# A change to a kernel

A Trainium2 kernel in Tile for eight cores. Each change is traced through the code before it is run; then its result is given, and at the end why.

## The inputs

From the reference program:

~~~python
kernel_name = 'mk_recurrent_d1_jaxref_r4_e9a0b2'
~~~

The reference program's inputs, by name, type and shape, before any split over the cores:

~~~text
L0_attn_x: bfloat16 [4, 1024, 256]
L0_attn_W_in: bfloat16 [8, 1024, 256]
L0_attn_conv_w: bfloat16 [8, 512, 4]
L0_attn_conv_b: bfloat16 [8, 512]
L0_attn_W_x: bfloat16 [8, 48, 512]
L0_attn_W_dt: bfloat16 [8, 512, 16]
L0_attn_b_dt: bfloat16 [8, 512]
L0_attn_A_log: bfloat16 [8, 512, 16]
L0_attn_D_par: bfloat16 [8, 512]
L0_attn_W_out: bfloat16 [8, 256, 512]
L0_ffn_Wr: bfloat16 [256, 8]
L0_ffn_W1: bfloat16 [8, 256, 1024]
L0_ffn_b1: bfloat16 [8, 1024]
L0_ffn_W2: bfloat16 [8, 1024, 256]
L0_ffn_b2: bfloat16 [8, 256]
~~~

## The kernel

This version passes the check below.

~~~python
from collections import deque
from contextlib import ExitStack
from concourse import mybir, bass
from concourse.libnrt import get_dma_mask_from_physical, logical_to_physical_core_id, PhysicalAddress
from concourse.masks import make_identity
BF = mybir.dt.bfloat16
F = mybir.dt.float32
ACT = mybir.ActivationFunctionType
OP = mybir.AluOpType
POOL = mybir.EngineType.Pool
DEPTH, T, TC, NCH = 8, 1024, 512, 2
NS = 16
FMAX = 3.4028234663852886e38
LIM = 1048576.0
XLIM = 1e24
MANUAL = {mybir.EngineType.Activation, mybir.EngineType.PE, mybir.EngineType.DVE}
def input_shard_spec():
    row = ("core_a", "core_b")
    return {
        "L0_attn_x": (row, None, None),
        "L0_attn_conv_w": (None, "hbm", None),
        "L0_attn_conv_b": (None, "hbm"),
        "L0_attn_W_dt": (None, "hbm", None),
        "L0_attn_b_dt": (None, "hbm"),
        "L0_attn_A_log": (None, "hbm", None),
        "L0_attn_D_par": (None, "hbm"),
    }
def kernel(tc, ins, outs):
    nc = tc.nc
    V, S, G, PE, SY = nc.vector, nc.scalar, nc.gpsimd, nc.tensor, nc.sync
    I = {k[3:]: v for k, v in ins.items()}
    I = {k.replace("attn_", "").replace("ffn_", ""): v for k, v in I.items()}
    out = outs[0]
    hs = SY.partition_id() % 2
    hv = V.partition_id() % 2
    with ExitStack() as st:
        cst = st.enter_context(tc.sbuf_pool(name="cst", bufs=1))
        dram = st.enter_context(tc.tile_pool(name="dr", bufs=1, space=bass.MemoryType.DRAM))
        ps = st.enter_context(tc.psum_pool(name="ps", bufs=3))
        psb = st.enter_context(tc.psum_pool(name="psb", bufs=3))
        psy = st.enter_context(tc.psum_pool(name="psy", bufs=1))
        def cl_tile(shape, dt, name):
            return ps.tile(shape, dt, name=name, tag="cl")
        idb = cst.tile([128, 128], BF, name="idb")
        make_identity(nc, idb[:])
        idf = cst.tile([128, 128], F, name="idf")
        make_identity(nc, idf[:])
        onec = cst.tile([128, 1], BF, name="onec")
        V.memset(onec[:], 1.0)
        ones = cst.tile([1, 128], BF, name="ones")
        V.memset(ones[:], 1.0)
        pown = cst.tile([1, NCH, TC], F, name="pown")
        ppar = cst.tile([1, NCH, TC], F, name="ppar")
        x32 = cst.tile([128, 2, T], F, name="x32")
        xb = cst.tile([128, 2, 3 + T], BF, name="xb")
        xto = cst.tile([128, 4, 256], BF, name="xto")
        gate = cst.tile([128, 4, 256], BF, name="gate")
        acc = cst.tile([128, 4, 256], F, name="acc")
        xob = cst.tile([128, 2, 4, 128], BF, name="xob")
        oh = cst.tile([128, 4, 8], F, name="oh")
        b1c = cst.tile([128, 8, 8], F, name="b1c")
        ur = cst.tile([128, NCH, 2, TC], BF, name="ur")
        yr = cst.tile([128, NCH, 2, TC], BF, name="yr")
        dB_d = [dram.tile([128 * 8193], BF, name=f"dB_d{i}") for i in range(2)]
        C_d = [dram.tile([16, TC], BF, name=f"C_d{i}") for i in range(2)]
        every = cst.tile([128, 8, 512], BF, name="every")
        every0 = dram.tile([8, 128, 512], BF, name="every0")
        def full(d, r):
            return d[0:128 * r].rearrange("(k r) -> k r", r=r)
        def diag(d, r):
            return d[:].rearrange("(k r) -> k r", r=r + 1)[:, 0:r].rearrange("k (n m) -> k n m", m=128)[:, :, 0]
        rt = st.enter_context(tc.sbuf_pool(name="rt", bufs=1))
        wt = st.enter_context(tc.sbuf_pool(name="wt", bufs=2))
        w1p = st.enter_context(tc.sbuf_pool(name="w1p", bufs=1))
        wt3 = st.enter_context(tc.sbuf_pool(name="wt3", bufs=3))
        cc = st.enter_context(tc.collective(replica_groups=[list(range(8))], shared_outs=[ur[:], yr[:], every[:], every0[:], ppar[:]], sems=8))
        def exchange(dst, src, sem):
            for arm in tc.SwitchCoreId([POOL], n=128):
                pd = logical_to_physical_core_id(arm.logical ^ 1, 0, trn_type="TRN2")
                mask = get_dma_mask_from_physical(arm.pa.phys, pd)
                pa = PhysicalAddress.from_phys(pd)
                cc.remote_dma(dst, src, remote_sem=sem, pid=pa.pnc, routing_id=pa.rid, dma_engine_mask=mask)
            cc.wait_inc(sem, bin(mask).count("1"), acquire=[dst])
        def prep_load(l):
            wi = w1p.tile([128, 4, 256], BF, name="wi")
            for j in range(2):
                SY.dma_start(wi[:, j, :], I["W_in"][l, bass.ds(hs * 256 + j * 128, 128), :])
                SY.dma_start(wi[:, 2 + j, :], I["W_in"][l, bass.ds(hs * 256 + 512 + j * 128, 128), :])
            cw = w1p.tile([128, 2, 4], BF, name="cw")
            SY.dma_start(cw[:], I["conv_w"][l].rearrange("(b p) r -> p b r", p=128))
            al = w1p.tile([128, 2, 16], BF, name="al")
            SY.dma_start(al[:], I["A_log"][l].rearrange("(b p) r -> p b r", p=128))
            vec = w1p.tile([128, 3, 2], BF, name="vec")
            for j, nm in enumerate(("conv_b", "b_dt", "D_par")):
                SY.dma_start(vec[:, j, :], I[nm][l].rearrange("(b p) -> p b", p=128))
            wd = w1p.tile([128, 2, 16], BF, name="wd")
            SY.dma_start(wd[:], I["W_dt"][l].rearrange("(b p) r -> p b r", p=128))
            wo = w1p.tile([128, 2, 2, 256], BF, name="wo")
            wx = w1p.tile([48, 2, 256], BF, name="wx")
            for s in range(2):
                off = hs * 256 if s == 0 else hs * (-256) + 256
                SY.dma_start(wx[:, s, :], I["W_x"][l, :, bass.ds(off, 256)])
                for db in range(2):
                    SY.dma_start(wo[:, db, s, :], I["W_out"][l, db * 128:(db + 1) * 128, bass.ds(off, 256)])
            return wi, cw, al, vec, wd, wo, wx
        def prep(l, W, loads):
            wi, cw, al, vec, wd, wo, wx = loads
            bias = wt.tile([128, 2, 2], F, name="bias")
            G.tensor_copy(bias[:], vec[:, 0:2, :])
            W["bias"] = bias
            dcw = w1p.tile([128, 8, 128], BF, name="dcw")
            for b in range(2):
                G.tensor_tensor(dcw[:, 4 * b:4 * b + 4], idb[:].unsqueeze(1).to_broadcast([128, 4, 128]), cw[:, b, :].unsqueeze(2).to_broadcast([128, 4, 128]), OP.mult)
            A = wt.tile([128, 2, NS], F, name="A")
            S.activation(A[:], al[:], ACT.Exp)
            G.tensor_scalar(A[:], A[:], -1.0, None, OP.mult)
            W["A"] = A
            dD = wt3.tile([128, 2, 128], BF, name="dD")
            G.tensor_tensor(dD[:], idb[:].unsqueeze(1).to_broadcast([128, 2, 128]), vec[:, 2, :].unsqueeze(2).to_broadcast([128, 2, 128]), OP.mult)
            W["dD"] = dD
            yield 1
            wxt = wt.tile([128, 4, 49], BF, name="wxt")
            V.memset(wxt[:, :, 48:49], 1.0)
            p = cl_tile([128, 4, 48], BF, "p_wx")
            for q in range(4):
                PE.transpose(p[:, q, :], wx[:, q // 2, (q % 2) * 128:(q % 2 + 1) * 128], idb[0:48, 0:48])
            S.activation(wxt[:, :, 0:48], p[:], ACT.Copy)
            W["wxt"] = wxt
            yield 1
            wdt = wt.tile([16, 2, 128], BF, name="wdt")
            p = cl_tile([16, 2, 128], BF, "p_wd")
            for cb in range(2):
                PE.transpose(p[:, cb, :], wd[:, cb, :], idb[:])
            S.activation(wdt[:], p[:], ACT.Copy)
            W["wdt"] = wdt
            yield 1
            wz = wt.tile([128, 2, 2, 128], BF, name="wz")
            p = cl_tile([128, 2, 2, 128], BF, "p_wz")
            for db in range(2):
                for cb in range(2):
                    PE.transpose(p[:, db, cb, :], wi[:, 2 + cb, db * 128:(db + 1) * 128], idb[:])
            S.activation(wz[:], p[:], ACT.Copy)
            W["wz"] = wz
            yield 1
            wk = wt.tile([128, 2, 2, 4, 128], BF, name="wk")
            for db in range(2):
                for cb in range(2):
                    p = cl_tile([128, 4, 128], F, "p_wk")
                    for k in range(4):
                        PE.matmul(p[:, k, :], wi[:, cb, db * 128:(db + 1) * 128], dcw[:, cb * 4 + k, :], start=True, stop=True)
                    S.activation(wk[:, db, cb], p[:], ACT.Copy)
                    yield 1
            W["wk"] = wk
            wot = wt3.tile([128, 4, 2, 128], BF, name="wot")
            p = cl_tile([128, 4, 2, 128], BF, "p_wo")
            for q in range(4):
                for db in range(2):
                    PE.transpose(p[:, q, db, :], wo[:, db, q // 2, (q % 2) * 128:(q % 2 + 1) * 128], idb[:])
                if q == 1:
                    yield 1
            S.activation(wot[:], p[:], ACT.Copy)
            W["wot"] = wot
            yield 1
        def router():
            xo32 = rt.tile([128, 2, 4, 128], F, name="xo32")
            for db in range(2):
                V.tensor_copy(xo32[:, db].rearrange("p (c b) k -> p c b k", b=2), x32[:, db, :].rearrange("p (c h k b) -> p c h b k", h=2, k=128, b=2)[:, :, bass.ds(hv, 1), :, :].squeeze(2))
            G.tensor_copy(xob[:], xo32[:])
            wr32 = rt.tile([128, 2, 8], F, name="wr32")
            V.tensor_copy(wr32[:], wr[:])
            pl = cl_tile([128, 4, 8], F, "pl")
            for c in range(4):
                for db in range(2):
                    PE.matmul(pl[:, c, :], xo32[:, db, c, :], wr32[:, db, :], start=(db == 0), stop=(db == 1))
            lg = rt.tile([128, 4, 8], F, name="lg")
            V.tensor_copy(lg[:], pl[:])
            mx = rt.tile([128, 4], F, name="mx")
            V.reduce_max(mx[:], lg[:], axis=mybir.AxisListType.X)
            mxb = mx[:].unsqueeze(2).to_broadcast([128, 4, 8])
            yield 1
            sh = rt.tile([128, 4, 8], F, name="sh")
            V.tensor_tensor(sh[:], lg[:], mxb, OP.subtract)
            S.activation(sh[:], sh[:], ACT.Exp)
            sm = rt.tile([128, 4], F, name="sm")
            V.reduce_sum(sm[:], sh[:], axis=mybir.AxisListType.X)
            pm = rt.tile([128, 4], F, name="pm")
            V.reciprocal(pm[:], sm[:])
            rank = rt.tile([128, 4, 8], F, name="rank")
            for e in range(8):
                V.memset(rank[:, :, e], float(8 - e))
            V.tensor_tensor(oh[:], lg[:], mxb, OP.is_ge)
            V.tensor_tensor(oh[:], oh[:], rank[:], OP.mult)
            V.reduce_max(mx[:], oh[:], axis=mybir.AxisListType.X)
            V.tensor_tensor(oh[:], oh[:], mxb, OP.is_equal)
            V.tensor_tensor(oh[:], oh[:], pm[:].unsqueeze(2).to_broadcast([128, 4, 8]), OP.mult)
            yield 1
            pb = cl_tile([128, 8, 8], BF, "pb")
            for fb in range(8):
                PE.transpose(pb[:, fb, :], b1r[:, fb * 128:(fb + 1) * 128], idb[0:8, 0:8])
            V.tensor_copy(b1c[:], pb[:])
            yield 1
        with ExitStack() as s1:
            p1 = s1.enter_context(tc.sbuf_pool(name="p1", bufs=1))
            xt = p1.tile([128, 8, 256], BF, name="xt")
            for q in range(2):
                SY.dma_start(xt[:, 4 * q:4 * q + 4, :], I["x"][0].rearrange("(t p) d -> p t d", p=128)[:, 4 * q:4 * q + 4, :])
            loads0 = prep_load(0)
            for c in range(NCH):
                SY.dma_start(xto[:, 2 * c:2 * c + 2, :], I["x"][0, bass.ds(hs * 256 + c * TC, 256), :].rearrange("(p b) d -> p b d", b=2))
            wr = rt.tile([128, 2, 8], BF, name="wr")
            SY.dma_start(wr[:], I["Wr"][:, :].rearrange("(b p) e -> p b e", p=128))
            b1r = rt.tile([8, 1024], BF, name="b1r")
            SY.dma_start(b1r[:], I["b1"][:, :])
            z = p1.tile([128, 4096], BF, name="zeros")
            G.memset(z[:], 0.0)
            for d in dB_d:
                for hh in range(2):
                    SY.dma_start(full(d, 8192)[:, hh * 4096:(hh + 1) * 4096], z[:])
            st6 = p1.tile([128, 8, 6], F, name="st6")
            mv = p1.tile([128, 8, 2], F, name="mv")
            for t in range(8):
                V.bn_stats(st6[:, t, :], xt[:, t, :])
                V.bn_aggr(mv[:, t, :], st6[:, t, :])
            rstd = p1.tile([128, 8], F, name="rstd")
            V.tensor_scalar(rstd[:], mv[:, :, 1], 1e-5, None, OP.add)
            S.activation(rstd[:], rstd[:], ACT.Ln)
            S.activation(rstd[:], rstd[:], ACT.Exp, scale=-0.5)
            xn = p1.tile([128, 8, 256], F, name="xn")
            for t in range(8):
                V.tensor_scalar(xn[:, t, :], xt[:, t, :], mv[:, t, 0:1], rstd[:, t:t + 1], OP.subtract, OP.mult)
            V.memset(xb[:, :, 0:3], 0.0)
            for q in range(2):
                for db in range(2):
                    pt = cl_tile([128, 512], F, "pt")
                    for j in range(4):
                        PE.transpose(pt[:, j * 128:(j + 1) * 128], xn[:, 4 * q + j, db * 128:(db + 1) * 128], idf[:])
                    S.activation(xb[:, db, 3 + q * 512:3 + (q + 1) * 512], pt[:], ACT.Copy)
                    V.tensor_copy(x32[:, db, q * 512:(q + 1) * 512], pt[:])
            Ws = {0: {}}
            for _ in prep(0, Ws[0], loads0):
                pass
        apool = st.enter_context(tc.sbuf_pool(name="apool", bufs=7))
        hpool = st.enter_context(tc.sbuf_pool(name="hpool", bufs=7))
        ctp = st.enter_context(tc.sbuf_pool(name="ctp", bufs=5))
        qp = st.enter_context(tc.sbuf_pool(name="qp", bufs=3))
        cl = st.enter_context(tc.sbuf_pool(name="cl", bufs=2))
        c1 = st.enter_context(tc.sbuf_pool(name="c1", bufs=1))
        def pre(l, c, W, R):
            i = l * NCH + c
            t0 = c * TC
            R["W"] = W
            u = cl.tile([128, 2, TC], BF, name="u")
            px = [cl_tile([128, TC], F, f"px{cb}") for cb in range(2)]
            for db in range(2):
                for cb in range(2):
                    for k in range(4):
                        PE.matmul(px[cb][:], W["wk"][:, db, cb, k, :], xb[:, db, t0 + k:t0 + k + TC], start=(k == 0 and db == 0), stop=(k == 3 and db == 1))
                    if db == 0 or cb == 0:
                        yield 1
            zs = cl.tile([128, 2, TC], BF, name="zs")
            pz = [cl_tile([128, TC], F, f"pz{cb}") for cb in range(2)]
            for cb in range(2):
                S.activation(u[:, cb], px[cb][:], ACT.Silu, bias=W["bias"][:, 0, cb:cb + 1])
            hold[0] = 1
            for cb in range(2):
                for db in range(2):
                    PE.matmul(pz[cb][:], W["wz"][:, db, cb, :], xb[:, db, 3 + t0:3 + t0 + TC], start=(db == 0), stop=(db == 1))
                if cb == 0:
                    yield 3
            for cb in range(2):
                S.activation(zs[:, cb], pz[cb][:], ACT.Silu)
            hold[0] = 0
            yield 2
            V.tensor_scalar(u[:], u[:], LIM, None, OP.min)
            exchange(ur[:, c], u[:], cc.sems[c])
            R["u"], R["zs"] = u, zs
            yield 6
            us = [u[:, 0, :], u[:, 1, :], ur[:, c, 0, :], ur[:, c, 1, :]]
            pd = cl_tile([49, TC], F, "pd")
            for q in range(4):
                PE.matmul(pd[:], W["wxt"][:, q, :], us[q], start=(q == 0), stop=(q == 3))
            xd = cl.tile([49, TC], BF, name="xd")
            R["xd"] = xd
            pbt = cl_tile([128, 4, NS], F, "pbt")
            for kb in range(4):
                for q in range(4):
                    PE.matmul(pbt[:, kb, :], us[q][:, kb * 128:(kb + 1) * 128], W["wxt"][:, q, 16:32], start=(q == 0), stop=(q == 3))
                if kb == 1:
                    yield 1
            V.tensor_scalar(xd[:], pd[:], LIM, -LIM, OP.min, OP.max)
            cd, dd = C_d[i % 2], dB_d[i % 2]
            SY.dma_start(cd[:], xd[32:48, :])
            yield 1
            bt = c1.tile([128, 4, NS], BF, name="bt")
            V.tensor_scalar(bt[:], pbt[:], LIM, -LIM, OP.min, OP.max)
            SY.dma_start(diag(dd, 8192), bt[:].rearrange("p b n -> p (b n)"))
            dl = cl.tile([128, 2, TC], BF, name="dl")
            pdt = [cl_tile([128, TC], F, f"pdt{cb}") for cb in range(2)]
            for cb in range(2):
                PE.matmul(pdt[cb][:], W["wdt"][:, cb, :], xd[0:16, :], start=True, stop=True)
            for cb in range(2):
                S.activation(dl[:, cb], pdt[cb][:], ACT.Softplus, bias=W["bias"][:, 1, cb:cb + 1])
            yield 1
            R["dB"] = []
            R["cb"] = []
            for q in range(4):
                dB = qp.tile([128, 4, 4, 128], BF, name="dB")
                if i == 0 and q == 0:
                    V.tensor_tensor(dB[:], idb[:].unsqueeze(1).unsqueeze(1).to_broadcast([128, 4, 4, 128]), bt[:, :, 0:4].unsqueeze(3).to_broadcast([128, 4, 4, 128]), OP.mult)
                else:
                    SY.dma_start(dB[:], full(dd, 8192).rearrange("p (b n m) -> p b n m", n=16, m=128)[:, :, 4 * q:4 * q + 4, :])
                R["dB"].append(dB)
                ct = qp.tile([128, 4, TC], BF, name="cbt")
                SY.dma_start(ct[:], cd[4 * q:4 * q + 4, :].unsqueeze(0).to_broadcast([128, 4, TC]))
                R["cb"].append(ct)
            yield 6
            du = c1.tile([128, 2, TC], BF, name="du")
            V.tensor_tensor(du[:], dl[:], u[:], OP.mult)
            R["dl"] = dl
            yield 1
            pT = cl_tile([128, 2, 4, 128], BF, "pT")
            for cb in range(2):
                for kb in range(4):
                    PE.transpose(pT[:, cb, kb, :], du[:, cb, kb * 128:(kb + 1) * 128], idb[:])
            duT = cl.tile([128, 2, 4, 128], BF, name="duT")
            S.activation(duT[:], pT[:], ACT.Copy)
            R["duT"] = duT
            yield 1
        def mass(l, c, R):
            xa = c1.tile([49, TC], BF, name="xa")
            S.activation(xa[:], R["xd"][:], ACT.Abs)
            yield 1
            pm_ = cl_tile([1, TC], F, "pmass")
            for cb in range(2):
                PE.matmul(pm_[:], onec[:], R["zs"][:, cb, :], start=(cb == 0), stop=False)
            PE.matmul(pm_[:], onec[0:49], xa[:], start=False, stop=True)
            yield 2
            if l == 0:
                S.activation(pown[:, c, :], pm_[:], ACT.Copy)
            else:
                ms = c1.tile([1, TC], F, name="ms")
                S.activation(ms[:], pm_[:], ACT.Copy)
                G.tensor_tensor(pown[:, c, :], pown[:, c, :], ms[:], OP.add)
            if l == DEPTH - 1:
                exchange(ppar[:, c], pown[:, c], cc.sems[6 + c])
            yield 1
        def post(l, c, R):
            W, py = R["W"], R["py"]
            xf = c1.tile([128, 2, 2, 128], F, name="xf")
            t0 = c * TC
            yg = c1.tile([128, 2, TC], BF, name="yg")
            for cb in range(2):
                V.scalar_tensor_tensor(yg[:, cb], R["zs"][:, cb], LIM, py[:, cb], OP.min, OP.mult)
            exchange(yr[:, c], yg[:], cc.sems[2 + c])
            yield 7
            ys = [yg[:, 0, :], yg[:, 1, :], yr[:, c, 0, :], yr[:, c, 1, :]]
            po = [cl_tile([128, TC], F, f"po{db}") for db in range(2)]
            for db in range(3):
                if db < 2:
                    for q in range(4):
                        PE.matmul(po[db][:], W["wot"][:, q, db, :], ys[q], start=(q == 0), stop=(q == 3))
                if db > 0 and l == DEPTH - 1:
                    own = "p (h k b) -> p h b k"
                    V.tensor_tensor(xf[:, db - 1].unsqueeze(1), po[db - 1][:].rearrange(own, h=2, b=2)[:, bass.ds(hv, 1)], x32[:, db - 1, t0:t0 + TC].rearrange(own, h=2, b=2)[:, bass.ds(hv, 1)], OP.add)
                elif db > 0:
                    V.tensor_tensor(x32[:, db - 1, t0:t0 + TC], po[db - 1][:], x32[:, db - 1, t0:t0 + TC], OP.add)
                    V.tensor_scalar(xb[:, db - 1, 3 + t0:3 + t0 + TC], x32[:, db - 1, t0:t0 + TC], XLIM, -XLIM, OP.min, OP.max)
                yield 1
            if l == DEPTH - 1:
                yield from final(c, xf)
        def moe_load(e):
            w1 = c1.tile([128, 2, 1024], BF, name="w1")
            w2 = c1.tile([128, 8, 256], BF, name="w2")
            b2 = c1.tile([1, 256], BF, name="b2")
            SY.dma_start(w1[:], I["W1"][e].rearrange("(b p) f -> p b f", p=128))
            SY.dma_start(w2[:], I["W2"][e].rearrange("(b p) f -> p b f", p=128))
            SY.dma_start(b2[:], I["b2"][e:e + 1, :])
            return w1, w2, b2
        def moe(e, loads):
            w1, w2, b2 = loads
            h = c1.tile([128, 8, 512], BF, name="h")
            for fb in range(8):
                ph = cl_tile([128, 512], F, "ph")
                for db in range(2):
                    PE.matmul(ph[:], w1[:, db, fb * 128:(fb + 1) * 128], xob[:, db].rearrange("p c k -> p (c k)"), start=(db == 0), stop=(db == 1))
                S.activation(h[:, fb, :], ph[:], ACT.Gelu, bias=b1c[:, fb, e:e + 1])
                hold[0] = 1 if fb < 7 else 0
                yield 1
            for c in range(4):
                po = cl_tile([128, 256], F, "po")
                for fb in range(8):
                    PE.matmul(po[:], h[:, fb, c * 128:(c + 1) * 128], w2[:, fb, :], start=(fb == 0), stop=False)
                    if fb == 3:
                        yield 1
                PE.matmul(po[:], ones[:], b2[:], start=False, stop=True)
                yield 1
                if e == 0:
                    V.tensor_scalar(acc[:, c, :], po[:], oh[:, c, e:e + 1], None, OP.mult)
                else:
                    V.scalar_tensor_tensor(acc[:, c, :], po[:], oh[:, c, e:e + 1], acc[:, c, :], OP.mult, OP.add)
                yield 1
            if e == 7:
                S.activation(gate[:], acc[:], ACT.Silu)
        def keep(c):
            init = 0.0 if c == 0 else pown[:, c - 1, TC - 1:TC]
            V.tensor_tensor_scan(pown[:, c, :], pown[:, c, :], ppar[:, c, :], init, OP.max, OP.max)
            ok = c1.tile([1, 2, 128], BF, name="ok")
            V.tensor_scalar(ok[:].unsqueeze(1), pown[:, c, :].rearrange("p (h k b) -> p h b k", h=2, b=2)[:, bass.ds(hv, 1), :, :], 0.99 * LIM, None, OP.is_lt)
            yield 1
            pk = cl_tile([128, 2], F, "pk")
            for b in range(2):
                PE.matmul(pk[:, b:b + 1], ok[:, b, :], onec[0:1], start=True, stop=True)
            yield 2
            kp = c1.tile([128, 2], F, name="kp")
            V.tensor_copy(kp[:], pk[:])
            for b in range(2):
                V.tensor_scalar(gate[:, 2 * c + b, :], gate[:, 2 * c + b, :], kp[:, b:b + 1], None, OP.mult)
            yield 1
        def final(c, xf):
            t0 = c * TC
            pf = cl_tile([128, 2, 256], F, "pf")
            for b in range(2):
                for db in range(2):
                    PE.transpose(pf[:, b, db * 128:(db + 1) * 128], xf[:, db, b, :], idf[:])
            yield 2
            s = c1.tile([128, 2, 256], F, name="sfin")
            o = c1.tile([128, 2, 256], BF, name="o")
            for b in range(2):
                V.scalar_tensor_tensor(s[:, b], pf[:, b], FMAX, gate[:, 2 * c + b, :], OP.min, OP.mult)
                V.scalar_tensor_tensor(o[:, b], s[:, b], -FMAX, xto[:, 2 * c + b, :], OP.max, OP.add)
            ev = every[:] if c else every0[:].rearrange("r p f -> p r f")
            inc = cc.remote_dma_broadcast_einops(ev, o[:].rearrange("p b d -> p (b d)"), remote_sem=cc.sems[4 + c], repeat="R p f -> S p R f")
            cc.wait_inc(cc.sems[4 + c], inc, acquire=[ev])
            for b in range(4):
                (SY if b % 2 == 0 else S).dma_start(out[b, t0:t0 + TC, :].rearrange("(r p b) d -> p r (b d)", r=2, b=2), ev[:, 2 * b:2 * b + 2])
            yield 1
        hold = [0]
        class Side:
            def __init__(self, *gens):
                self.q, self.wait = deque(gens), 0
            def step(self):
                if self.wait > 0:
                    self.wait -= 1
                    return False
                while self.q:
                    d = next(self.q[0], None)
                    if d is None:
                        self.q.popleft()
                        continue
                    self.wait = d - 1
                    return True
                return False
            def drain(self):
                while self.q:
                    self.wait = 0
                    self.step()
        n = DEPTH * NCH
        LA, LAG, LB, NSTEP = 12, 6, 1, 32
        Rs = {0: {}}
        order = [(q, cb, j) for q in range(4) for cb in range(2) for j in range(4)]
        def emit_exp(i, s):
            R = Rs[i]
            q, cb, j = order[s]
            if j % 2 == 0:
                R.setdefault("a", {})[s // 2] = apool.tile([128, 2, TC], F, name="a")
            S.activation(R["a"][s // 2][:, j % 2, :], R["dl"][:, cb, :], ACT.Exp, scale=R["W"]["A"][:, cb, 4 * q + j:4 * q + j + 1])
        def emit_b(i, s):
            R = Rs[i]
            q, cb, j = order[s]
            bp = psb.tile([128, TC], F, name="bp")
            for kb in range(4):
                PE.matmul(bp[:, kb * 128:(kb + 1) * 128], R["duT"][:, cb, kb, :], R["dB"][q][:, kb, j, :], start=True, stop=True)
            R.setdefault("bs", {})[s] = bp
        def emit_y(i, s):
            R = Rs[i]
            q, cb, j = order[s]
            if s == 0:
                R["py"] = psy.tile([128, 2, TC], F, name="py")
            py = R["py"]
            if q == 0 and j == 0:
                PE.matmul(py[:, cb, :], R["W"]["dD"][:, cb, :], R["u"][:, cb, :], start=True, stop=False)
            PE.matmul(py[:, cb, :], idb[:], R["ct"].pop(s), start=False, stop=(q == 3 and j == 3))
        with tc.manual_schedule(engines=MANUAL):
            Side(pre(0, 0, Ws[0], Rs[0])).drain()
            exp_at, y_q = [0, 0], deque()
            hc = ml = None
            ploads = prep_load(1)
            b_at = [0, 0]
            moe_at = {2 * e + 1: e for e in range(7)} | {14: 7}
            def advance_exp(i, s, most):
                while most > 0:
                    ei, es = exp_at
                    if ei >= n or ei * NSTEP + es > i * NSTEP + s + LA or ei not in Rs or "dl" not in Rs[ei]:
                        return
                    emit_exp(ei, es)
                    es += 1
                    exp_at[:] = [ei, es] if es < NSTEP else [ei + 1, 0]
                    most -= 1
            def advance_b(i, s):
                while b_at[0] * NSTEP + b_at[1] <= i * NSTEP + s + LB:
                    bi, bs = b_at
                    if bi >= n or bi not in Rs or "duT" not in Rs[bi]:
                        return
                    emit_b(bi, bs)
                    bs += 1
                    b_at[:] = [bi, bs] if bs < NSTEP else [bi + 1, 0]
            for i in range(n):
                l, c = divmod(i, NCH)
                chain, fill = [], []
                fill.append(mass(l, c, Rs[i]))
                if i > 0:
                    def late(i=i):
                        yield 2 * LAG
                        while any(a == i - 1 for a, _ in y_q):
                            yield 1
                        yield from post(*divmod(i - 1, NCH), Rs[i - 1])
                    chain.append(late())
                if i == 0:
                    fill.append(router())
                if c == 0 and l + 1 < DEPTH:
                    Ws[l + 1] = {}
                    fill.insert(0, prep(l + 1, Ws[l + 1], ploads))
                elif c == 1 and l + 2 < DEPTH:
                    ploads = prep_load(l + 2)
                if i + 1 in moe_at:
                    ml = moe_load(moe_at[i + 1])
                if i in moe_at:
                    fill.insert(0, moe(moe_at[i], mloads))
                mloads = ml
                if i + 1 < n:
                    ln, cn = divmod(i + 1, NCH)
                    Rs[i + 1] = {}
                    chain.append(pre(ln, cn, Ws[ln], Rs[i + 1]))
                if i == n - 1:
                    fill += [keep(0), keep(1)]
                chain, fill = Side(*chain), Side(*fill)
                if i == 0:
                    chain.wait = fill.wait = 12
                    advance_exp(0, 0, LA)
                new = cl.tile([128, 2, NS], F, name="hc")
                for s in range(NSTEP):
                    q, cb, j = order[s]
                    if not hold[0]:
                        advance_exp(i, s, 3 if s == 0 and i == 0 else 2)
                    while exp_at[0] < i or exp_at[0] == i and exp_at[1] <= s:
                        advance_exp(i, s, 1)
                    if s == NSTEP - 1:
                        chain.drain()
                        fill.drain()
                    R = Rs[i]
                    advance_b(i, s)
                    busy = s < NSTEP - 1 and chain.step()
                    if j % 2 == 0:
                        H = hpool.tile([128, 2, TC], BF, name="H")
                    init = 0.0 if c == 0 else hc[:, cb, 4 * q + j:4 * q + j + 1]
                    V.tensor_tensor_scan(H[:, j % 2, :], R["a"][s // 2][:, j % 2, :], R["bs"].pop(s)[:], init, OP.mult, OP.add)
                    if j % 2 == 1:
                        R["a"].pop(s // 2)
                        if c < NCH - 1:
                            G.tensor_copy(new[:, cb, 4 * q + j - 1:4 * q + j + 1], H[:, :, TC - 1])
                        ct = ctp.tile([128, 2, TC], BF, name="ct")
                        (V if i == n - 1 and s >= NSTEP - 3 else G).tensor_tensor(ct[:], H[:], R["cb"][q][:, j - 1:j + 1, :], OP.mult)
                        R.setdefault("ct", {})
                        for k in range(2):
                            R["ct"][s - 1 + k] = ct[:, k, :]
                            y_q.append((i, s - 1 + k))
                    most = 2
                    while y_q and most > 0:
                        yi, ys_ = y_q[0]
                        if i * NSTEP + s - (yi * NSTEP + ys_) < LAG or (ys_ < 4 and yi == i and s < LAG + 3):
                            break
                        y_q.popleft()
                        emit_y(yi, ys_)
                        most -= 1
                    if s < NSTEP - 1:
                        busy = chain.step() or busy
                        if not busy or s % 3 == 0:
                            fill.step()
                hc = new
            while y_q:
                emit_y(*y_q.popleft())
            Side(post(DEPTH - 1, 1, Rs[n - 1])).drain()
~~~

## The check

Each version is built for the chip and then run in the instruction-level simulator with its race detector on. The run must end, and the outputs must be finite and agree with the reference within bounds. A version can fail by a data race, a semaphore race, a deadlock, NaN or inf, wrong values, a read of memory that it has not written, or a refusal by the build. The simulator fills memory that was never written with NaN and refuses most reads of bytes that still belong to an earlier tile. Tile gives a tile its slot at its first write; tiles of one tag take their slots in the order in which the code first writes them, while other ready work may be reordered; a deadlock over slots is found when the kernel is built.

## Change 1, to the kernel above

~~~diff
--- before.py
+++ after.py
@@ -13,6 +13,7 @@
 FMAX = 3.4028234663852886e38
 LIM = 1048576.0
 XLIM = 1e24
+BIG, ALOG = 1e20, 41.0
 MANUAL = {mybir.EngineType.Activation, mybir.EngineType.PE, mybir.EngineType.DVE}
 def input_shard_spec():
     row = ("core_a", "core_b")
@@ -37,7 +38,7 @@
         cst = st.enter_context(tc.sbuf_pool(name="cst", bufs=1))
         dram = st.enter_context(tc.tile_pool(name="dr", bufs=1, space=bass.MemoryType.DRAM))
         ps = st.enter_context(tc.psum_pool(name="ps", bufs=3))
-        psb = st.enter_context(tc.psum_pool(name="psb", bufs=3))
+        psb = st.enter_context(tc.psum_pool(name="psb", bufs=2))
         psy = st.enter_context(tc.psum_pool(name="psy", bufs=1))
         def cl_tile(shape, dt, name):
             return ps.tile(shape, dt, name=name, tag="cl")
@@ -49,13 +50,13 @@
         V.memset(onec[:], 1.0)
         ones = cst.tile([1, 128], BF, name="ones")
         V.memset(ones[:], 1.0)
-        pown = cst.tile([1, NCH, TC], F, name="pown")
-        ppar = cst.tile([1, NCH, TC], F, name="ppar")
+        pown = cst.tile([1, NCH, TC], BF, name="pown")
+        ppar = cst.tile([1, NCH, TC], BF, name="ppar")
         x32 = cst.tile([128, 2, T], F, name="x32")
         xb = cst.tile([128, 2, 3 + T], BF, name="xb")
         xto = cst.tile([128, 4, 256], BF, name="xto")
-        gate = cst.tile([128, 4, 256], BF, name="gate")
-        acc = cst.tile([128, 4, 256], F, name="acc")
+        acc = cst.tile([128, 4, 256], BF, name="acc")
+        gate = acc
         xob = cst.tile([128, 2, 4, 128], BF, name="xob")
         oh = cst.tile([128, 4, 8], F, name="oh")
         b1c = cst.tile([128, 8, 8], F, name="b1c")
@@ -112,7 +113,8 @@
             for b in range(2):
                 G.tensor_tensor(dcw[:, 4 * b:4 * b + 4], idb[:].unsqueeze(1).to_broadcast([128, 4, 128]), cw[:, b, :].unsqueeze(2).to_broadcast([128, 4, 128]), OP.mult)
             A = wt.tile([128, 2, NS], F, name="A")
-            S.activation(A[:], al[:], ACT.Exp)
+            G.tensor_scalar(A[:], al[:], ALOG, -ALOG, OP.min, OP.max)
+            S.activation(A[:], A[:], ACT.Exp)
             G.tensor_scalar(A[:], A[:], -1.0, None, OP.mult)
             W["A"] = A
             dD = wt3.tile([128, 2, 128], BF, name="dD")
@@ -240,9 +242,9 @@
             for _ in prep(0, Ws[0], loads0):
                 pass
         apool = st.enter_context(tc.sbuf_pool(name="apool", bufs=7))
-        hpool = st.enter_context(tc.sbuf_pool(name="hpool", bufs=7))
-        ctp = st.enter_context(tc.sbuf_pool(name="ctp", bufs=5))
-        qp = st.enter_context(tc.sbuf_pool(name="qp", bufs=3))
+        hpool = st.enter_context(tc.sbuf_pool(name="hpool", bufs=6))
+        ctp = st.enter_context(tc.sbuf_pool(name="ctp", bufs=6))
+        qp = st.enter_context(tc.sbuf_pool(name="qp", bufs=4))
         cl = st.enter_context(tc.sbuf_pool(name="cl", bufs=2))
         c1 = st.enter_context(tc.sbuf_pool(name="c1", bufs=1))
         def pre(l, c, W, R):
@@ -305,8 +307,8 @@
             R["cb"] = []
             for q in range(4):
                 dB = qp.tile([128, 4, 4, 128], BF, name="dB")
-                if i == 0 and q == 0:
-                    V.tensor_tensor(dB[:], idb[:].unsqueeze(1).unsqueeze(1).to_broadcast([128, 4, 4, 128]), bt[:, :, 0:4].unsqueeze(3).to_broadcast([128, 4, 4, 128]), OP.mult)
+                if i == 0 and q < 2:
+                    (V if q == 0 else G).tensor_tensor(dB[:], idb[:].unsqueeze(1).unsqueeze(1).to_broadcast([128, 4, 4, 128]), bt[:, :, 4 * q:4 * q + 4].unsqueeze(3).to_broadcast([128, 4, 4, 128]), OP.mult)
                 else:
                     SY.dma_start(dB[:], full(dd, 8192).rearrange("p (b n m) -> p b n m", n=16, m=128)[:, :, 4 * q:4 * q + 4, :])
                 R["dB"].append(dB)
@@ -316,6 +318,13 @@
             yield 6
             du = c1.tile([128, 2, TC], BF, name="du")
             V.tensor_tensor(du[:], dl[:], u[:], OP.mult)
+            if c > 0:
+                a0 = cl.tile([128, 2, NS], F, name="a0")
+                V.tensor_tensor(a0[:], W["A"][:], dl[:, :, 0:1].to_broadcast([128, 2, NS]), OP.mult)
+                S.activation(a0[:], a0[:], ACT.Exp)
+                R["a0"] = a0
+                R["inj"] = cl.tile([128, 2, NS], BF, name="inj")
+            V.memset(dl[:, :, 0:1], BIG)
             R["dl"] = dl
             yield 1
             pT = cl_tile([128, 2, 4, 128], BF, "pT")
@@ -331,26 +340,22 @@
             S.activation(xa[:], R["xd"][:], ACT.Abs)
             yield 1
             pm_ = cl_tile([1, TC], F, "pmass")
-            for cb in range(2):
-                PE.matmul(pm_[:], onec[:], R["zs"][:, cb, :], start=(cb == 0), stop=False)
+            if l > 0:
+                PE.matmul(pm_[:], onec[0:1], pown[:, c, :], start=True, stop=False)
+            for cb in range(2):
+                PE.matmul(pm_[:], onec[:], R["zs"][:, cb, :], start=(cb == 0 and l == 0), stop=False)
             PE.matmul(pm_[:], onec[0:49], xa[:], start=False, stop=True)
             yield 2
-            if l == 0:
-                S.activation(pown[:, c, :], pm_[:], ACT.Copy)
-            else:
-                ms = c1.tile([1, TC], F, name="ms")
-                S.activation(ms[:], pm_[:], ACT.Copy)
-                G.tensor_tensor(pown[:, c, :], pown[:, c, :], ms[:], OP.add)
+            S.activation(pown[:, c, :], pm_[:], ACT.Copy)
             if l == DEPTH - 1:
                 exchange(ppar[:, c], pown[:, c], cc.sems[6 + c])
             yield 1
         def post(l, c, R):
-            W, py = R["W"], R["py"]
+            W = R["W"]
             xf = c1.tile([128, 2, 2, 128], F, name="xf")
             t0 = c * TC
-            yg = c1.tile([128, 2, TC], BF, name="yg")
-            for cb in range(2):
-                V.scalar_tensor_tensor(yg[:, cb], R["zs"][:, cb], LIM, py[:, cb], OP.min, OP.mult)
+            emit_yg(l * NCH + c, 1)
+            yg = R["yg"]
             exchange(yr[:, c], yg[:], cc.sems[2 + c])
             yield 7
             ys = [yg[:, 0, :], yg[:, 1, :], yr[:, c, 0, :], yr[:, c, 1, :]]
@@ -405,7 +410,7 @@
             init = 0.0 if c == 0 else pown[:, c - 1, TC - 1:TC]
             V.tensor_tensor_scan(pown[:, c, :], pown[:, c, :], ppar[:, c, :], init, OP.max, OP.max)
             ok = c1.tile([1, 2, 128], BF, name="ok")
-            V.tensor_scalar(ok[:].unsqueeze(1), pown[:, c, :].rearrange("p (h k b) -> p h b k", h=2, b=2)[:, bass.ds(hv, 1), :, :], 0.99 * LIM, None, OP.is_lt)
+            V.tensor_scalar(ok[:].unsqueeze(1), pown[:, c, :].rearrange("p (h k b) -> p h b k", h=2, b=2)[:, bass.ds(hv, 1), :, :], 0.95 * LIM, None, OP.is_lt)
             yield 1
             pk = cl_tile([128, 2], F, "pk")
             for b in range(2):
@@ -455,34 +460,45 @@
                     self.wait = 0
                     self.step()
         n = DEPTH * NCH
-        LA, LAG, LB, NSTEP = 12, 6, 1, 32
+        LA, LAG, LB, NSTEP, NPAIR = 12, 6, 1, 32, 16
         Rs = {0: {}}
-        order = [(q, cb, j) for q in range(4) for cb in range(2) for j in range(4)]
+        order = [(q, cb, j) for cb in range(2) for q in range(4) for j in range(4)]
         def emit_exp(i, s):
             R = Rs[i]
             q, cb, j = order[s]
             if j % 2 == 0:
                 R.setdefault("a", {})[s // 2] = apool.tile([128, 2, TC], F, name="a")
             S.activation(R["a"][s // 2][:, j % 2, :], R["dl"][:, cb, :], ACT.Exp, scale=R["W"]["A"][:, cb, 4 * q + j:4 * q + j + 1])
-        def emit_b(i, s):
+        def emit_b(i, p):
             R = Rs[i]
-            q, cb, j = order[s]
-            bp = psb.tile([128, TC], F, name="bp")
-            for kb in range(4):
-                PE.matmul(bp[:, kb * 128:(kb + 1) * 128], R["duT"][:, cb, kb, :], R["dB"][q][:, kb, j, :], start=True, stop=True)
-            R.setdefault("bs", {})[s] = bp
+            bp = psb.tile([128, 2, TC], F, name="bp")
+            for k in range(2):
+                q, cb, j = order[2 * p + k]
+                for kb in range(4):
+                    carry = kb == 0 and i % NCH > 0
+                    PE.matmul(bp[:, k, kb * 128:(kb + 1) * 128], R["duT"][:, cb, kb, :], R["dB"][q][:, kb, j, :], start=True, stop=not carry)
+                    if carry:
+                        PE.matmul(bp[:, k, 0:1], idb[:], R["inj"][:, cb, 4 * q + j:4 * q + j + 1], start=False, stop=True)
+            R.setdefault("bs", {})[p] = bp
+        def emit_inj(i, cb, hc):
+            R = Rs[i]
+            V.tensor_tensor(R["inj"][:, cb], R["a0"][:, cb], hc[:, cb], OP.mult)
         def emit_y(i, s):
             R = Rs[i]
             q, cb, j = order[s]
-            if s == 0:
-                R["py"] = psy.tile([128, 2, TC], F, name="py")
-            py = R["py"]
             if q == 0 and j == 0:
-                PE.matmul(py[:, cb, :], R["W"]["dD"][:, cb, :], R["u"][:, cb, :], start=True, stop=False)
-            PE.matmul(py[:, cb, :], idb[:], R["ct"].pop(s), start=False, stop=(q == 3 and j == 3))
+                R["py"] = psy.tile([128, TC], F, name="py")
+                PE.matmul(R["py"][:], R["W"]["dD"][:, cb, :], R["u"][:, cb, :], start=True, stop=False)
+            PE.matmul(R["py"][:], idb[:], R["ct"].pop(s), start=False, stop=(q == 3 and j == 3))
+        def emit_yg(i, cb):
+            R = Rs[i]
+            if cb == 0:
+                R["yg"] = cl.tile([128, 2, TC], BF, name="yg")
+            V.scalar_tensor_tensor(R["yg"][:, cb], R["zs"][:, cb], LIM, R["py"][:], OP.min, OP.mult)
+            gated.add((i, cb))
         with tc.manual_schedule(engines=MANUAL):
             Side(pre(0, 0, Ws[0], Rs[0])).drain()
-            exp_at, y_q = [0, 0], deque()
+            exp_at, y_q, gated, late_yg = [0, 0], deque(), set(), []
             hc = ml = None
             ploads = prep_load(1)
             b_at = [0, 0]
@@ -496,14 +512,14 @@
                     es += 1
                     exp_at[:] = [ei, es] if es < NSTEP else [ei + 1, 0]
                     most -= 1
-            def advance_b(i, s):
-                while b_at[0] * NSTEP + b_at[1] <= i * NSTEP + s + LB:
+            def advance_b(i, p):
+                while b_at[0] * NPAIR + b_at[1] <= i * NPAIR + p + LB:
                     bi, bs = b_at
                     if bi >= n or bi not in Rs or "duT" not in Rs[bi]:
                         return
                     emit_b(bi, bs)
                     bs += 1
-                    b_at[:] = [bi, bs] if bs < NSTEP else [bi + 1, 0]
+                    b_at[:] = [bi, bs] if bs < NPAIR else [bi + 1, 0]
             for i in range(n):
                 l, c = divmod(i, NCH)
                 chain, fill = [], []
@@ -542,37 +558,46 @@
                     q, cb, j = order[s]
                     if not hold[0]:
                         advance_exp(i, s, 3 if s == 0 and i == 0 else 2)
-                    while exp_at[0] < i or exp_at[0] == i and exp_at[1] <= s:
-                        advance_exp(i, s, 1)
-                    if s == NSTEP - 1:
-                        chain.drain()
-                        fill.drain()
                     R = Rs[i]
-                    advance_b(i, s)
-                    busy = s < NSTEP - 1 and chain.step()
-                    if j % 2 == 0:
+                    p = s // 2
+                    if s % 2 == 0:
+                        while exp_at[0] < i or exp_at[0] == i and exp_at[1] <= s + 1:
+                            advance_exp(i, s, 1)
+                        if s == 2 and c > 0:
+                            emit_inj(i, 1, hc)
+                        if s == NSTEP - 2:
+                            chain.drain()
+                            fill.drain()
+                            if c + 1 < NCH:
+                                emit_inj(i + 1, 0, new)
+                        advance_b(i, p)
+                        busy = s < NSTEP - 2 and chain.step()
                         H = hpool.tile([128, 2, TC], BF, name="H")
-                    init = 0.0 if c == 0 else hc[:, cb, 4 * q + j:4 * q + j + 1]
-                    V.tensor_tensor_scan(H[:, j % 2, :], R["a"][s // 2][:, j % 2, :], R["bs"].pop(s)[:], init, OP.mult, OP.add)
-                    if j % 2 == 1:
-                        R["a"].pop(s // 2)
+                        flat = "p k t -> p (k t)"
+                        V.tensor_tensor_scan(H[:].rearrange(flat), R["a"].pop(p)[:].rearrange(flat), R["bs"].pop(p)[:].rearrange(flat), 0.0, OP.mult, OP.add)
                         if c < NCH - 1:
-                            G.tensor_copy(new[:, cb, 4 * q + j - 1:4 * q + j + 1], H[:, :, TC - 1])
+                            G.tensor_copy(new[:, cb, 4 * q + j:4 * q + j + 2], H[:, :, TC - 1])
                         ct = ctp.tile([128, 2, TC], BF, name="ct")
-                        (V if i == n - 1 and s >= NSTEP - 3 else G).tensor_tensor(ct[:], H[:], R["cb"][q][:, j - 1:j + 1, :], OP.mult)
-                        R.setdefault("ct", {})
+                        (V if i == n - 1 and s >= NSTEP - 4 else G).tensor_tensor(ct[:], H[:], R["cb"][q][:, j:j + 2, :], OP.mult)
                         for k in range(2):
-                            R["ct"][s - 1 + k] = ct[:, k, :]
-                            y_q.append((i, s - 1 + k))
-                    most = 2
-                    while y_q and most > 0:
-                        yi, ys_ = y_q[0]
-                        if i * NSTEP + s - (yi * NSTEP + ys_) < LAG or (ys_ < 4 and yi == i and s < LAG + 3):
-                            break
-                        y_q.popleft()
-                        emit_y(yi, ys_)
-                        most -= 1
-                    if s < NSTEP - 1:
+                            R.setdefault("ct", {})[s + k] = ct[:, k, :]
+                            y_q.append((i, s + k))
+                        while late_yg:
+                            emit_yg(*late_yg.pop())
+                        most = 4
+                        while y_q and most > 0:
+                            yi, ys_ = y_q[0]
+                            before = (yi, 0) if ys_ == 16 else (yi - 1, 1)
+                            if i * NSTEP + s - (yi * NSTEP + ys_) < LAG - 1 or ys_ % 16 == 0 and before[0] >= 0 and before not in gated:
+                                break
+                            y_q.popleft()
+                            emit_y(yi, ys_)
+                            if ys_ == 15:
+                                late_yg.append((yi, 0))
+                            most -= 1
+                    else:
+                        busy = s < NSTEP - 2 and chain.step()
+                    if s < NSTEP - 2:
                         busy = chain.step() or busy
                         if not busy or s % 3 == 0:
                             fill.step()
~~~

### Trace

1. Hunks in order.
 - Constants BIG and ALOG are added.
 - `psb` goes from 3 slots to 2, with a larger tile later.
 - `pown` and `ppar` become bf16. `acc` becomes bf16 and `gate` is the same tile.
 - `A_log` is clamped on Pool before Exp.
 - `hpool` 7 to 6, `ctp` 5 to 6, `qp` 3 to 4.
 - `dB` for i=0, q=1 is built on Pool.
 - `a0` and `inj` tiles are new, and column 0 of `dl` becomes BIG.
 - `mass` accumulates the old `pown` on PE.
 - `yg` moves from c1 to cl and is written in halves. `py` is one bank per `cb`.
 - The `keep` threshold becomes 0.95.
 - `order` is now cb-outer. Scans cover pairs of 1024 elements, and drains move to s=30.

2. PSUM. `ps` holds three one-bank slots. `psb` holds two `[128, 2, TC]` fp32 tiles of 4096 bytes, so four banks. `psy` holds `[128, TC]`, one bank. 3+4+1=8, exactly the PSUM.

3. SBUF, bytes per partition after the change, small tiles rounded to 32.
 - cst 40384, rt 6720, wt 12416, w1p 7360, wt3 7680.
 - apool 28672, hpool 12288, ctp 12288, qp 4×8192=32768.
 - cl 2×11584=23168, c1 25760.
 - The total is 209504. The Trainium skill's SBUF page gives about 208 KiB usable, so about 3,300 bytes remain. The passing version comes to 209120 by the same count, so growth is 384 bytes.

4. Does the flat scan leak state from one row of the pair to the next? `V.memset(dl[:, :, 0:1], BIG)` makes a[0]=exp(A·1e20). With the clamp, |A| lies between exp(-41)≈1.6e-18 and exp(41)≈6.4e17. The exponent is therefore between about -156 and -6.4e37: finite in fp32, and its exp underflows to 0. State entering each row is multiplied by zero, so c=0 starts from zero. The `du` and `a0` instructions read `dl` earlier in the code, and Tile orders the memset after them. `R["dl"] = dl` follows the memset, so no exp is emitted sooner.

5. Is the carry right for c=1? Element 0 must be a0·h+du·B. `a0` is exp(A·dl[0]) from the true `dl`, and `inj` is a0·hc in bf16. In `emit_b`, the kb=0 matmul starts, then `PE.matmul(bp[:, k, 0:1], idb[:], ..., start=False, stop=True)` adds at column 0. The kb=1 start clears the bank's bits only after that add, and clears no data, as the skill's PSUM page states. Columns 1 to 127 see no stop, but that page gives `last_mm` no effect. The k=1 row is in the other bank. Values are correct.

6. Who writes `inj` before the first read? At s=30 of c=0, `chain.drain()` completes pre(i+1), so `R["a0"]` exists. Then `emit_inj(i + 1, 0, new)` runs, and only afterwards does `advance_b(i, 15)` reach (i+1, 0). `new[:, 0]` was filled at s=0..14. The cb=1 half is written at s=2 of the next chunk, while pair 8 is emitted at p=7, s=14. `hc` is complete because its last copy stands at s=30 of the previous chunk. Closed.

7. Pair indices. At even s, j is 0 or 2, so `j:j + 2` and `4 * q + j:4 * q + j + 2` cover both rows. `while ... exp_at[1] <= s + 1` guarantees both halves of `a`. Lookahead 12 makes pairs p to p+6 live, seven `apool` slots; the one needed for p+6 was read by scan p-1, emitted earlier. `bp`: pair p+1 is emitted at p and takes the slot of p-1, already scanned. No cycle.

8. `py` with one slot. Entries 14 and 15 are emitted at s=20 and `late_yg` gets (i,0). At s=22 `emit_yg` runs before the pump, so entry 16 finds (i,0) in `gated` and opens a new `py`. Entries 30 and 31 go at s=4 of the next chunk. `late` yields 12; at two steps per s, its 13th step is the first of s=6. The queue then holds nothing of i-1, so `post` calls `emit_yg(..., 1)`, and entry (i,0) is pumped later in that same s. Reader precedes successor each time. For i=0, `before[0]` is -1 and passes. At the end entries 26 to 31 remain, all cb=1; the loop drains them and `post` gates.

9. `ctp`: pair p is consumed at p+3, so six slots suffice. Does `qp` stall? dB q0 of i is last read by pair 9, emitted at p=8; i+1's q0 DMA takes that slot well before p=15. q3 needs ct of pair 15, which depends on nothing behind those loads on SY. For i=0 the Pool-built q=1 reads `bt[:, :, 4 * q:4 * q + 4]`, the diagonal layout of the DMA form.

10. `ps` tag "cl" has three slots. The chain holds at most two tiles across a yield (px, pd/pbt, po), the side work one. The change adds no tile to this tag, and per-s stepping stays two chain steps.

11. Could `final(0)` at i=15 read `gate` before `keep(0)`? Post starts at chain step 13 and reads `gate` at step 25, s=12. Fill steps run at s=0 to 9; mass takes four, and keep(0) writes `gate` on the eighth, s=7. It comes first.

12. bf16 `pown`: K=1 matmul of `onec[0:1]` with `pown` is legal, its old value read before ACT overwrites. Eight roundings of at most 0.4% stay inside the widened margin. The bf16 `init` pointer is readable at its own dtype by the skill's scalar-operand page. The exchange has bf16 on both sides. `acc` is bf16, but `oh` is nonzero for one expert, so later additions are of zero. The Silu in place is elementwise.

13. Operands: the scan reads one PSUM input over two banks; the skill says one instruction may read several banks. Pool touches only SBUF in `al`, `A`, `bt` and `dB`.

14. Remote reuse of `ur` and `yr`: a peer's next `yr` needs this core's next `u`, which follows the `po` matmuls that read `yr`. Splitting `yg` does not move the send, which comes after both halves.

15. Weighing. No fault was found. The riskiest new access is the carry add into column 0, closed by its position between the kb=0 and kb=1 starts and by `emit_inj` preceding `advance_b`. Residual doubt lies in the stop flags and in slot scheduling on SY. The forecast is a pass.

Verdict before the run: it passes the check (chance of passing: 79 in 100).

### Result

The version passed the check.

## Why change 1 passed

A near version produced NaN or inf:

~~~text
concourse.bass_interp.WorkerFailure: Worker process crashed during simulation: 1 (exit code 1), 2 (exit code 1), 3 (exit code 1), 4 (exit code 1), 5 (exit code 1), 6 (exit code 1), 7 (exit code 1), 8 (exit code 1)
Worker 1 raised bass_rust.NonfiniteError: dt.bfloat16@dl_535_set:[[1024, 128], [1, 512]]_scaled_and_biased has 128 nonfinite elements, 0.1953125%
(The other workers' errors are in this exception's `raised`, and on stderr.)
~~~

From that version to this one (the hunks that bear on the fault; 7 others are left out):

~~~diff
--- before.py
+++ after.py
@@ -14,5 +14,5 @@
 LIM = 1048576.0
 XLIM = 1e24
-BIG, AMIN = 1e30, 1e-27
+BIG, ALOG = 1e20, 41.0
 MANUAL = {mybir.EngineType.Activation, mybir.EngineType.PE, mybir.EngineType.DVE}
 def input_shard_spec():
@@ -242,5 +243,5 @@
                 pass
         apool = st.enter_context(tc.sbuf_pool(name="apool", bufs=7))
-        hpool = st.enter_context(tc.sbuf_pool(name="hpool", bufs=5))
+        hpool = st.enter_context(tc.sbuf_pool(name="hpool", bufs=6))
         ctp = st.enter_context(tc.sbuf_pool(name="ctp", bufs=6))
         qp = st.enter_context(tc.sbuf_pool(name="qp", bufs=4))
@@ -354,5 +353,5 @@
         def post(l, c, R):
             W = R["W"]
-            xf = c1.tile([128, 2, 2, 128], F, name="xf", tag="w1")
+            xf = c1.tile([128, 2, 2, 128], F, name="xf")
             t0 = c * TC
             emit_yg(l * NCH + c, 1)
~~~

The place that could most easily have broken is the row reset. `tensor_tensor_scan` over `"p k t -> p (k t)"` with initial 0.0 carries state from the first row of a pair into the second. `V.memset(dl[:, :, 0:1], BIG)` must therefore make each row's first decay exactly zero while `scale * dl` stays finite.

Two lines set that range: `BIG, ALOG = 1e20, 41.0` and `G.tensor_scalar(A[:], al[:], ALOG, -ALOG, OP.min, OP.max)`. |A| lies between about 1.6e-18 and 6.4e17, so the product runs from about -156 to -6.4e37. Its exp is zero throughout, and it stays below the fp32 maximum of 3.4e38.

The near version had `BIG, AMIN = 1e30, 1e-27`. The line that used `AMIN` is not printed; the name and value suggest a bound on |A| from below only. With `BIG` at 1e30 the product overflows once |A| passes about 3.4e8, an `A_log` above about 19.6. The message reports 128 nonfinite elements in `dl..._scaled_and_biased`, 0.1953125% of 128×512. That count fits one element on each of the 128 partitions, as the `BIG` in column 0 would give; the message shows neither the column nor the sign.

The refusal of a nonfinite intermediate comes from the message. The bounds of the version that passed come from its code, and the near version's threshold from its printed `BIG`. The skill's ScalarE page says Exp turns −Inf into 0, so the chip might have given the wanted zero; not run there.

The trace in hindsight. Step 4 decided it: it took `A` to both clamp ends and found the product "finite in fp32", the property the near version lacked, with exp zero. Step 15 named the carry add as the riskiest access instead, yet the range had already been closed. Recounted: SBUF 209504 and 209120 bytes, eight PSUM banks, entries 14 and 15 at s=20, and `gate` written at s=7 against read at s=12. The pass settles, for the builder and simulator, step 15's doubts about the stop flags and slot scheduling on SY. It says nothing of them on a chip.

To carry over. When a sentinel times a data-dependent scale is meant to underflow an exp, compute the product at both ends of the scale's range: large enough for zero at the small end, below the fp32 maximum at the large end.
